# A change to a kernel

A Trainium2 kernel in raw Bass. Each change is traced through the code before it is run; then its result is given, and at the end why.

## The inputs

The reference program's inputs, by name, type and shape:

~~~text
x: float32 [3125, 256]
src: int32 [50000]
dst: int32 [50000]
L0_gnn_W_in: float32 [256, 256]
L0_gnn_b_in: float32 [256]
L0_gnn_W_out: float32 [256, 256]
L0_gnn_b_out: float32 [256]
L1_gnn_W0: float32 [256, 256]
L1_gnn_att_src0: float32 [1, 8, 32]
L1_gnn_att_dst0: float32 [1, 8, 32]
L1_gnn_b0: float32 [256]
L1_gnn_W1: float32 [64, 256]
L1_gnn_att_src1: float32 [1, 1, 64]
L1_gnn_att_dst1: float32 [1, 1, 64]
L1_gnn_b1: float32 [64]
L2_gnn_W: float32 [256, 256]
L2_gnn_att_src: float32 [4, 64]
L2_gnn_att_dst: float32 [4, 64]
L2_gnn_bias: float32 [256]
L3_gnn_weight: float32 [256, 256]
L3_gnn_attn_l: float32 [4, 64]
L3_gnn_attn_r: float32 [4, 64]
~~~

## The kernel

This version passes the check below. Parts that the changes do not touch are left out, as marked.

~~~python
import concourse.bass as bass
from concourse import mybir
from contextlib import ExitStack
F32 = mybir.dt.float32
I32 = mybir.dt.int32
BF16 = mybir.dt.bfloat16
ALU = mybir.AluOpType
ACT = mybir.ActivationFunctionType
AX = mybir.AxisListType
DVE_ENGINE = mybir.EngineType.DVE
PE_ENGINE = mybir.EngineType.PE
N, D, E = 3125, 256, 50000
P = 128
NT = -(-N // P)
NPAD = NT * P
NLAST = N - (NT - 1) * P
ET = -(-E // P)
STEPS = ET + NT - 1
HALF = 4
RING = 8
OHR = 4
# ... lines 22 to 25 left out
TG = -(-ET // P)
PADF = 4096.0
# ... lines 28 to 34 stand in the diff
KSTEPS = 6
BIG = 3.0e38
EPS_LN = 1e-5
CH = 5
def gnn_kernel(nc, x_in, src_in, dst_in, win, b_in, wout, b_out, w0, as0, ad0, b0,
               w2, as2, ad2, b2, w3, al3, ar3, out):
    ctx = ExitStack()
    with ctx:
        def sb(name, shape, dt=F32):
            return ctx.enter_context(nc.sbuf_tensor(name, shape, dt))
# ... lines 45 to 47 left out
        def sem(name):
            s = nc.alloc_semaphore(name=name)
            phase_sems.append(s)
            return s
        def end_phase():
            nc.clear_and_free_semaphores(phase_sems)
            nc.all_engine_barrier()
            phase_sems.clear()
        def dram(name, shape, dt=F32):
            return nc.dram_tensor(name, shape, dt, kind="Internal").ap()
        t_term = dram("t_term", (NPAD, D))
        t_h1 = dram("t_h1", (NPAD, D + 8))
        t_h2 = dram("t_h2", (NPAD, D + 4))
        t_h3 = dram("t_h3", (NPAD, D + 4))
        t_as1 = dram("t_as1", (NPAD, 8))
        t_as2 = dram("t_as2", (NPAD, 4))
        t_al3 = dram("t_al3", (NPAD, 4))
        t_mx1 = dram("t_mx1", (P * RUN, 8))
        t_mx2 = dram("t_mx2", (P * RUN, 4))
        def rows(t):
            return t.rearrange("(b p) d -> p b d", p=P)
        x = sb("x", [P, NT, D])
        feat = sb("feat", [P, NT * SW])
        acc = sb("acc", [P, NT * SW])
# ... lines 72 to 78 stand in the diff
        msg_flat = sb("msg_flat", [P, RING * HALF * SW])
# ... lines 80 to 92 stand in the diff
        score_tab = sb("score_tab", [P, NT * MAXH])
        run_place = sb("run_place", [P, RUNPAD])
        run_tile = sb("run_tile", [P, RUNPAD])
        small_ring = sb("small_ring", [P, MAXPC * MAXH])
# ... lines 97 to 101 left out
        head_src = sb("head_src", [P, NT], I32)
        head_dst = sb("head_dst", [P, NT], I32)
# ... lines 104 to 107 left out
        stat = sb("stat", [P, 4, NT])
        kinv = sb("kinv", [P, KSTEPS])
        ident = sb("ident", [P, P])
# ... lines 111 to 115 left out
        psum_a = pb("psum_a", [P, 4, 512])
        psum_t = pb("psum_t", [P, 2, 512])
        psum_tb = psum_t[:, :, :].bitcast(BF16)
        psum_e = pb("psum_e", [P, 2, 512])
# ... lines 120 to 143 left out
        v_loaded = sem("v_loaded")
# ... lines 145 to 153 left out
        w_copied = sem("w_copied")
        tables_ready = sem("tables_ready")
        with nc.Block() as block:
            @block.sync
            def _(sp):
                sp.wait_ge(pads_set, 5)
                for k, a in enumerate((src_in, dst_in)):
                    full = (TG - 1) * P
# ... lines 162 to 174 left out
                sp.dma_start(prev_i[0:1, 1:RUN], dst_in[0:RUN - 1].rearrange("(p e) -> p e", p=1)).then_inc(runs_loaded, 16)
                sp.dma_start(prev_i[1:P - 1, :], dst_in[RUN - 1:whole - 1].rearrange("(p e) -> p e", e=RUN)).then_inc(runs_loaded, 16)
                sp.dma_start(prev_i[P - 1:P, 0:RLAST], dst_in[whole - 1:E - 1].rearrange("(p e) -> p e", p=1)).then_inc(runs_loaded, 16)
            @block.scalar
            def _(act):
                act.dma_start(wraw[:, 0, :, :], win.rearrange("(k p) n -> p k n", p=P)).then_inc(w_loaded, 16)
                act.dma_start(wraw[:, 1, :, :], wout.rearrange("(k p) n -> p k n", p=P)).then_inc(w_loaded, 16)
                act.dma_start(wraw[:, 2, :, :], w0.rearrange("(k p) n -> p k n", p=P)).then_inc(w_loaded, 16)
# ... lines 183 to 190 stand in the diff
                    act.dma_start(att[:, k, :], a.rearrange("(a n) -> a n", a=1).to_broadcast([P, D])).then_inc(v_loaded, 16)
                act.wait_ge(x_loaded, 32)
# ... lines 193 to 199 stand in the diff
                nc.gpsimd.memset(raw_i[:, 1, :, :], int(PADF)).then_inc(pads_set, 1)
# ... lines 201 to 203 left out
                nc.gpsimd.memset(ident[:, :], 0.0).then_inc(pool_step, 1)
                nc.gpsimd.memset(lower[:, :], 1.0).then_inc(pool_step, 1)
                nc.gpsimd.memset(ones[:, :], 1.0).then_inc(pool_step, 1)
                nc.gpsimd.memset(acc[:, 2048:2048 + 2 * SPAD], 0.0).then_inc(pool_step, 1)
# ... lines 208 to 214 left out
            def _(pe):
                pe.wait_ge(consts_set, 2)
                pe.wait_ge(w_loaded, 48)
                for w in range(3):
                    for k in range(2):
                        for j in range(2):
                            last = nc.tensor.transpose(psum_a[:, w, k * D + j * P:k * D + (j + 1) * P],
# ... lines 222 to 231 left out
            def _(dve):
                done = [0]
                def link(ins):
                    done[0] += 1
                    ins.then_inc(setup_chain, 1)
                    dve.wait_ge(setup_chain, done[0])
# ... lines 238 to 278 left out
                link(V.tensor_scalar(run_cut[:, :], run_cut[:, :], -BIG, None, ALU.mult))
                link(V.tensor_scalar(part_i, run_src[:, :], P - 1, None, ALU.bitwise_and))
                link(V.tensor_copy(run_place[:, :], part_i))
# ... lines 282 to 288 stand in the diff
        def split_thirds(link, V, value, parts):
            for i in range(3):
# ... lines 291 to 339 stand in the diff
            fetched = [sem(f"{name}_fetched{a}") for a in range(RING)]
            idx_copied = sem(name + "_e_idx_copied")
            gate = sem(name + "_e_gate")
# ... lines 343 to 351 left out
            chain = sem(name + "_e_chain")
# ... lines 353 to 378 left out
            with nc.Block() as block:
                if not heads:
                    @block.sync
                    def _(sp):
                        def one(r):
                            for c in range(EC):
                                sp.wait_ge(term_ready, r * EC + c + 1)
                                sp.dma_start(rows(table)[:, c * CH:(c + 1) * CH, :],
                                             feat3[:, c * CH:(c + 1) * CH, 0:D]).then_inc(table_ready, 16)
                        loop_passes(sp, one)
                        sp.wait_ge(table_ready, 16 * EC * passes)
# ... lines 390 to 417 left out
                    def turn(g, a):
                        pe.wait_ge(oh_ready, g + 1)
                        for k in range(HALF):
                            last = nc.tensor.transpose(psum_tb[:, a % 2, k * P:(k + 1) * P], onehot_b(a % OHR, k), ident_b[:, :])
                        last.then_inc(t_done, 1)
# ... lines 423 to 475 left out
                    def copy_turned(g, a):
                        act.wait_ge(t_done, g + 1)
                        nc.scalar.copy(onehot_t[:, a % 2, :, :].rearrange("p k e -> p (k e)"),
                                       psum_tb[:, a % 2, 0:HALF * P]).then_inc(oht_ready, 1)
                    def exp(g, a):
                        act.wait_ge(z_ready, g + 1)
                        nc.scalar.activation(msg[:, a * HALF:(a + 1) * HALF, D:D + heads], z[:, a % 2, :, 0:heads],
                                             ACT.Exp).then_inc(w_ready, 1)
# ... lines 484 to 505 left out
                def _(dve):
# ... lines 507 to 536 left out
                    def one(r):
# ... lines 538 to 579 left out
                        V.tensor_scalar(invdeg[:, :], invdeg[:, :], kinv[:, bass.ds(r, 1)], None, ALU.mult).then_inc(chain, 1)
                        dve.wait_ge(chain, r * ECH + 4)
                        for c in range(EC):
                            b = slice(c * CH, (c + 1) * CH)
                            V.tensor_tensor(feat3[:, b, 0:D], acc3[:, b, 0:D],
                                            invdeg[:, b].unsqueeze(2).to_broadcast([P, CH, D]), ALU.mult).then_inc(term_ready, 1)
                        dve.wait_ge(term_ready, r * EC + EC)
                        V.tensor_tensor(total[:, :, :], total[:, :, :], feat3[:, :, 0:D], ALU.add).then_inc(total_added, 1)
                        dve.wait_ge(table_ready, (r * EC + EC) * 16)
# ... lines 589 to 741 stand in the diff
            pool_from = groups * HALF
            fetched = [sem(f"{name}_mf{a}") for a in range(2)]
            idx_copied = sem(name + "_m_idx")
            gate = sem(name + "_m_gate")
            gate_dve = sem(name + "_m_gate_dve")
# ... lines 747 to 756 left out
            chain = sem(name + "_m_chain")
            scanned = sem(name + "_m_scanned")
            turned = sem(name + "_m_turned")
# ... lines 760 to 772 left out
            QN = NT * nh
# ... lines 774 to 783 left out
            with nc.Block() as block:
# ... lines 785 to 808 left out
                def _(sp):
                    sp.wait_ge(scores_ready, 1)
                    sp.dma_start(t_mx.rearrange("(p j) h -> p (j h)", p=P), scan_s).then_inc(stored, 16)
                    sp.wait_ge(stored, 16)
                @block.tensor
                def _(pe):
                    def turn(g, a):
                        pe.wait_ge(oh_ready, g + 1)
                        for k in range(HALF):
                            last = nc.tensor.transpose(psum_tb[:, a % 2, k * P:(k + 1) * P], onehot_b(a, k), ident_b[:, :])
                        last.then_inc(t_done, 1)
# ... lines 820 to 845 left out
                def _(act):
                    def copy_turned(g, a):
                        act.wait_ge(t_done, g + 1)
                        nc.scalar.copy(onehot_tb[:, a % 2, 0:HALF * P],
                                       psum_tb[:, a % 2, 0:HALF * P]).then_inc(oht_ready, 1)
                    def group(g, a, first):
                        act.wait_ge(spread, g + 2)
                        copy_turned(g + AHEAD, (a + AHEAD) % OHR)
                    copy_turned(0, 0)
                    copy_turned(1, 1)
                    act.wait_ge(spread, 1)
                    copy_turned(2, 2)
                    loop_groups(act, group)
                    act.wait_ge(asked, 1)
                    nc.scalar.activation(wself[:, :, 0:nh], wself[:, :, 0:nh], ACT.Exp).then_inc(answered, 1)
                @block.vector
                def _(dve):
                    V = nc.vector
                    n = [0]
                    def link(ins):
                        n[0] += 1
                        ins.then_inc(chain, 1)
                        dve.wait_ge(chain, n[0])
# ... lines 869 to 872 left out
                    def group(g, a, first):
# ... lines 874 to 884 left out
                        for j in range(2):
                            q3 = ohq[:, b, 2 * j:2 * j + 2, :].unsqueeze(3).to_broadcast([P, 2, NT, nh])
                            V.tensor_tensor(sel[:, b, 2 * j:2 * j + 2, :].rearrange("p k (q h) -> p k q h", h=nh),
                                            psum_a[:, 2 * b + j, 0:2 * QN].rearrange("p (k q h) -> p k q h", k=2, h=nh),
                                            q3, ALU.mult).then_inc(picked if j else picked_half, 1)
                        dve.wait_ge(picked_half, g + 1)
# ... lines 891 to 896 stand in the diff
                    make_onehot(0, 0)
# ... lines 898 to 902 left out
                    for h in range(nh):
                        V.tensor_tensor_scan(scan3[:, :, h], run_cut[:, :], edge3[:, 0:RUN, h], -BIG,
                                             ALU.add, ALU.max).then_inc(chain, 1)
# ... lines 906 to 940 left out
        def last_edges():
            chain = sem("le_chain")
            summed = sem("le_summed")
            with nc.Block() as block:
                @block.tensor
                def _(pe):
                    nc.tensor.matmul(psum_a[:, 0, 0:NT], lower[:, :], deg[:, :], start=True, stop=True).then_inc(summed, 1)
                    nc.tensor.matmul(psum_a[:, 1, 0:NT], ones[:, :], deg[:, :], start=True, stop=True).then_inc(summed, 1)
                @block.vector
                def _(dve):
                    V = nc.vector
                    n = [0]
                    def link(ins):
                        n[0] += 1
                        ins.then_inc(chain, 1)
                        dve.wait_ge(chain, n[0])
# ... lines 957 to 959 left out
                    link(V.tensor_tensor_scan(stat[:, 0, :], stat[:, 3, :], stat[:, 1, :], 0.0, ALU.add, ALU.add))
                    link(V.tensor_tensor(stat[:, 0, :], stat[:, 0, :], stat[:, 3, :], ALU.subtract))
                    link(V.tensor_tensor(stat[:, 0, :], stat[:, 0, :], psum_a[:, 0, 0:NT], ALU.add))
                    link(V.tensor_scalar(stat[:, 0, :], stat[:, 0, :], -1.0, 0.0, ALU.add, ALU.max))
                    link(V.tensor_copy(last_edge[:, :], stat[:, 0, :]))
# ... lines 965 to 1012 stand in the diff
        'L2_gnn_bias', 'L3_gnn_weight', 'L3_gnn_attn_l', 'L3_gnn_attn_r']
# ... lines 1014 to 1030 left out
~~~

## The check

Each version is built for the chip and then run in the instruction-level simulator with its race detector on. The run must end, and the outputs must be finite and agree with the reference within bounds. A version can fail by a data race, a semaphore race, a deadlock, NaN or inf, wrong values, a read of memory that it has not written, or a refusal by the build. The simulator fills memory that was never written with NaN and refuses most reads of bytes that still belong to an earlier tile. The race detector takes semaphore waits and drains, with what follows from them, as order. Queue order serves between TensorE's matmuls and transposes, except in the row-tile case below; on another engine it does not order a compute instruction's write after an earlier compute instruction's read, whatever the distance. It also counts as data races, when nothing orders them, two engines on one PSUM bank and 32-partition quadrant, reads included; two matmuls from different row tiles of one tiling mode into one bank and quadrant; and two Pool instructions in which different Q7 cores both read or both write the same 16 partitions, the cores being counted from each operand's start partition. A wait on an engine's compute instruction covers its earlier compute instructions. Most reads of SBUF or PSUM bytes last written under another tensor's name are refused, padding included.

## Change 1, to the kernel above

~~~diff
--- before.py
+++ after.py
@@ -28,7 +28,7 @@
 RUN = -(-E // P)
 RUNPAD = -(-RUN // 8) * 8
 PTURNS = 4
-MAXPC = 34
+MAXPC = 38
 RLAST = E - (P - 1) * RUN
 MAXH = 8
 SW = D + 2 * MAXH
@@ -72,7 +72,7 @@
         total = sb("total", [P, NT, D])
         feat3 = feat[:, :].rearrange("p (b w) -> p b w", w=SW)
         acc3 = acc[:, :].rearrange("p (b w) -> p b w", w=SW)
-        weights = sb("weights", [P, 5, 2, D])
+        weights = sb("weights", [P, 5, 2, SW])
         wraw = sb("wraw", [P, 3, 2, D])
         bias = sb("bias", [P, 4, D])
         att = sb("att", [P, 6, D])
@@ -80,13 +80,21 @@
         msg = msg_flat[:, :].rearrange("p (s w) -> p s w", w=SW)
         tmp = msg_flat[:, 0:NT * D]
         tmp3 = tmp.rearrange("p (b d) -> p b d", d=D)
+        xs = msg_flat[:, NT * D:(NT + CH) * D].rearrange("p (t d) -> p t d", d=D)
         onehot = sb("onehot", [P, OHR, HALF, P])
+        xt = onehot[:, :, :, :].rearrange("p s k e -> p (s k e)")[:, 0:CH * D].rearrange(
+            "p (t d) -> p t d", d=D)
         onehot_t = sb("onehot_t", [P, 2, HALF, P])
         onehot_tb = onehot_t[:, :, :, :].rearrange("p s k e -> p s (k e)").bitcast(BF16)
         z = sb("z", [P, 2, HALF, MAXH])
         node_ad = sb("node_ad", [P, NT * 2 * MAXH])
         node_ad3 = node_ad[:, :].rearrange("p (b w) -> p b w", w=2 * MAXH)
         score_tab_b = sb("score_tab_b", [P, 3, NT * MAXH], BF16)
+        norm_part = sb("norm_part", [P, CH, 6])
+        mean_var = sb("mean_var", [P, CH, 2])
+        rstd = sb("rstd", [P, CH])
+        shift = sb("shift", [P, CH])
+        rden = sb("rden", [P, CH, MAXH])
         wself = sb("wself", [P, NT, MAXH])
         mx = sb("mx", [P, NT, MAXH])
         idx_ring = sb("idx_ring", [P, max(RING * HALF, MAXPC)], I32)
@@ -183,8 +191,8 @@
                 act.wait_ge(pads_set, 5)
                 act.dma_start(x[:, 0:NT - 1, :], x_in[0:(NT - 1) * P, :].rearrange("(b p) d -> p b d", p=P)).then_inc(x_loaded, 16)
                 act.dma_start(x[0:NLAST, NT - 1, :], x_in[(NT - 1) * P:N, :]).then_inc(x_loaded, 16)
-                act.dma_start(weights[:, 3, :, :], w2.rearrange("(k p) n -> p k n", p=P)).then_inc(v_loaded, 16)
-                act.dma_start(weights[:, 4, :, :], w3.rearrange("(k p) n -> p k n", p=P)).then_inc(v_loaded, 16)
+                act.dma_start(weights[:, 3, :, 0:D], w2.rearrange("(k p) n -> p k n", p=P)).then_inc(v_loaded, 16)
+                act.dma_start(weights[:, 4, :, 0:D], w3.rearrange("(k p) n -> p k n", p=P)).then_inc(v_loaded, 16)
                 for k, a in enumerate((b_in, b_out, b0, b2)):
                     act.dma_start(bias[:, k, :], a.rearrange("(a n) -> a n", a=1).to_broadcast([P, D])).then_inc(v_loaded, 16)
                 for k, a in enumerate((as0, ad0, as2, ad2, al3, ar3)):
@@ -193,7 +201,7 @@
                 act.wait_ge(v_loaded, 192)
                 for w in range(3):
                     act.wait_ge(w_turned, w + 1)
-                    nc.scalar.copy(weights[:, w, :, :], psum_a[:, w, :].rearrange("p (k n) -> p k n", k=2)).then_inc(w_copied, 1)
+                    nc.scalar.copy(weights[:, w, :, 0:D], psum_a[:, w, :].rearrange("p (k n) -> p k n", k=2)).then_inc(w_copied, 1)
             @block.gpsimd
             def _(pool):
                 nc.gpsimd.memset(raw_i[:, 0, :, :], 0).then_inc(pads_set, 1)
@@ -282,7 +290,7 @@
                 link(V.tensor_copy(run_tile[:, :], run_src[:, :]))
                 link(V.tensor_tensor(run_tile[:, :], run_tile[:, :], run_place[:, :], ALU.subtract))
                 link(V.tensor_scalar(run_tile[:, :], run_tile[:, :], 1.0 / P, None, ALU.mult))
-                V.memset(acc[:, 0:16], 0.0).then_inc(tables_ready, 1)
+                V.memset(weights[:, :, :, D:SW], 0.0).then_inc(tables_ready, 1)
                 dve.wait_ge(tables_ready, 1)
         def onehot_b(slot, k):
             return onehot[:, slot, k, :].bitcast(BF16)[:, 1:2 * P:2]
@@ -291,49 +299,239 @@
                 link(V.tensor_copy(parts[i], value))
                 if i < 2:
                     link(V.tensor_tensor(value, value, parts[i], ALU.subtract))
-        def project(name, source, w):
-            staged = sem(name + "_staged")
+        def transposed_at(t):
+            return psum_t[:, t // 2, (t % 2) * D:(t % 2 + 1) * D] if t < 4 else psum_e[:, 1, 0:D]
+        def product_at(t, width):
+            return psum_a[:, t, 0:width] if t < 4 else psum_e[:, 0, 0:width]
+        def linker(eng, chain, c, per_chunk):
+            n = [0]
+            def link(ins):
+                n[0] += 1
+                assert n[0] <= per_chunk
+                ins.then_inc(chain, 1)
+                eng.wait_ge(chain, c * per_chunk + n[0])
+            return link
+        def norm_sums(dve, link, gate, y_tile):
+            V = nc.vector
+            dve.sem_inc(gate, 1)
+            for t in range(CH - 1):
+                V.bn_stats(norm_part[:, t, :], y_tile(t))
+            link(V.bn_stats(norm_part[:, CH - 1, :], y_tile(CH - 1)))
+            dve.sem_inc(gate, 1)
+            for t in range(CH - 1):
+                V.bn_aggr(mean_var[:, t, :], norm_part[:, t, :])
+            link(V.bn_aggr(mean_var[:, CH - 1, :], norm_part[:, CH - 1, :]))
+        def advance(name, kind, w, heads_in=0, heads_out=0, bias_row=0, t_feat=None, t_score=None, score_at=D):
+            norm = kind in ("plain", "elu", "relu")
+            sums = kind in ("elu", "relu")
+            width = SW if norm else D
+            NC = NT // CH
+            xs_ready = sem(name + "_xs_ready")
             turned = sem(name + "_turned")
-            copied = sem(name + "_copied")
+            xt_ready = sem(name + "_xt_ready")
             product = sem(name + "_product")
+            drained = sem(name + "_drained")
+            kept = sem(name + "_kept")
+            stats_ready = sem(name + "_stats_ready")
+            var_ready = sem(name + "_var_ready")
+            root_done = sem(name + "_root_done")
+            branch_ready = sem(name + "_branch_ready")
+            biased = sem(name + "_biased")
+            exp_done = sem(name + "_exp_done")
+            silu_done = sem(name + "_silu_done")
+            chain = sem(name + "_chain")
+            chain_sum = sem(name + "_chain_sum")
             stored = sem(name + "_stored")
-            gate = sem(name + "_gate")
-            stage = acc[:, 0:CH * D]
-            xt = acc[:, CH * D:2 * CH * D]
-            turn = psum_t[:, :, :].rearrange("p a b -> p (a b)")
-            prod = psum_a[:, :, :].rearrange("p a b -> p (a b)")[:, 0:CH * D]
-            src_flat = source[:, :, :].rearrange("p b d -> p (b d)")
-            turn_e = psum_e[:, 0, 0:D]
+            gate_act = sem(name + "_gate_act")
+            gate_dve = sem(name + "_gate_dve")
+            gate_pool = sem(name + "_gate_pool")
+            def chunk(t3, c):
+                return t3[:, bass.ds(c * CH, CH), 0:D]
+            def tile(t3, c, t, n=D):
+                return t3[:, bass.ds(c * CH + t, 1), 0:n].rearrange("p b d -> p (b d)")
             with nc.Block() as block:
+                @block.tensor
+                def _(pe):
+                    with pe.Fori(0, NC) as c:
+                        def turn(t):
+                            pe.wait_ge(xs_ready, c * CH + t + 1)
+                            for k in range(2):
+                                last = nc.tensor.transpose(transposed_at(t)[:, k * P:(k + 1) * P],
+                                                           xs[:, t, k * P:(k + 1) * P], ident[:, :])
+                            last.then_inc(turned, 1)
+                        def multiply(t):
+                            pe.wait_ge(xt_ready, c * CH + t + 1)
+                            pe.wait_ge(drained, c * CH + t + 1)
+                            for k in range(2):
+                                last = nc.tensor.matmul(product_at(t, width), xt[:, t, k * P:(k + 1) * P],
+                                                        weights[:, w, k, 0:width], start=(k == 0), stop=(k == 1))
+                            last.then_inc(product, 1)
+                        turn(0)
+                        for t in range(1, CH):
+                            turn(t)
+                            multiply(t - 1)
+                        multiply(CH - 1)
                 @block.scalar
                 def _(act):
-                    with act.Fori(0, NT // CH) as c:
-                        nc.scalar.copy(stage, src_flat[:, bass.ds(c * (CH * D), CH * D)]).then_inc(staged, 1)
-                        act.wait_ge(turned, c + 1)
-                        nc.scalar.copy(xt[:, 0:4 * D], turn).then_inc(copied, 1)
-                        nc.scalar.copy(xt[:, 4 * D:5 * D], turn_e).then_inc(copied, 1)
-                        act.wait_ge(product, c + 1)
-                        act.sem_inc(gate, 1)
+                    def fill(c, t):
+                        if norm:
+                            if t == 0:
+                                act.wait_ge(var_ready, c + 1)
+                                nc.scalar.activation(rstd[:, :], rstd[:, :], ACT.Sqrt).then_inc(root_done, 1)
+                                act.wait_ge(stats_ready, c + 1)
+                                act.wait_ge(kept, c + 1)
+                                act.sem_inc(gate_act, 1)
+                            nc.scalar.activation(xs[:, t, :], tile(total, c, t), ACT.Identity,
+                                                 bias=shift[:, t:t + 1], scale=rstd[:, t:t + 1]).then_inc(xs_ready, 1)
+                        else:
+                            nc.scalar.copy(xs[:, t, :], tile(x if kind == "in" else total, c, t)).then_inc(xs_ready, 1)
+                    def copy_turned(c, t):
+                        act.wait_ge(turned, c * CH + t + 1)
+                        if not norm:
+                            act.wait_ge(drained, c * CH + t + 1)
+                        act.sem_inc(gate_act, 1)
+                        nc.scalar.copy(xt[:, t, :], transposed_at(t)).then_inc(xt_ready, 1)
+                    def drain(c, t):
+                        act.wait_ge(product, c * CH + t + 1)
+                        act.sem_inc(gate_act, 1)
+                        nc.scalar.copy(tile(feat3, c, t, SW), product_at(t, SW)).then_inc(drained, 1)
+                    def exp(c):
+                        if norm:
+                            act.wait_ge(biased, c + 1)
+                        else:
+                            act.wait_ge(drained, (c + 1) * CH + CH)
+                        act.sem_inc(gate_act, 1)
+                        nc.scalar.activation(chunk(tmp3, c), chunk(total, c), ACT.Exp,
+                                             scale=1.0 if norm else -1.0).then_inc(exp_done, 1)
+                    def one(c, exp_between=False):
+                        for t in range(CH + 2):
+                            if t < CH:
+                                fill(c, t)
+                            if 1 <= t <= CH:
+                                copy_turned(c, t - 1)
+                            if norm and t >= 2:
+                                drain(c, t - 2)
+                            if exp_between and t == 2:
+                                exp(c - 1)
+                    if norm:
+                        act.sem_inc(drained, CH)
+                    if kind == "elu":
+                        exp(0)
+                        with act.Fori(0, NC - 1) as c:
+                            exp(c + 1)
+                            one(c)
+                        one(NC - 1)
+                    elif kind == "in":
+                        one(0)
+                        with act.Fori(1, NC) as c:
+                            one(c, True)
+                        exp(NC - 1)
+                    else:
+                        with act.Fori(0, NC) as c:
+                            one(c)
+                if norm:
+                    @block.gpsimd
+                    def _(pool):
+                        def add_bias(c):
+                            pool.wait_ge(branch_ready, c + 1)
+                            pool.sem_inc(gate_pool, 1)
+                            nc.gpsimd.tensor_tensor(chunk(total, c), chunk(total, c),
+                                                    bias[:, bias_row, :].unsqueeze(1).to_broadcast([P, CH, D]),
+                                                    ALU.add).then_inc(biased, 1)
+                        def keep(c):
+                            pool.wait_ge(xs_ready, c * CH + CH)
+                            pool.sem_inc(gate_pool, 1)
+                            nc.gpsimd.tensor_copy(chunk(x, c), xs[:, :, :]).then_inc(kept, 1)
+                        pool.sem_inc(kept, 1)
+                        if sums:
+                            add_bias(0)
+                            with pool.Fori(0, NC - 1) as c:
+                                add_bias(c + 1)
+                                keep(c)
+                            keep(NC - 1)
+                        else:
+                            with pool.Fori(0, NC) as c:
+                                keep(c)
+                if norm or kind == "in":
+                    @block.sync
+                    def _(sp):
+                        with sp.Fori(0, NC) as c:
+                            if norm:
+                                sp.wait_ge(drained, c * CH + 2 * CH)
+                                sp.dma_start(rows(t_feat)[:, bass.ds(c * CH, CH), :],
+                                             feat3[:, bass.ds(c * CH, CH), 0:D + heads_out]).then_inc(stored, 16)
+                                sp.dma_start(rows(t_score)[:, bass.ds(c * CH, CH), :],
+                                             feat3[:, bass.ds(c * CH, CH), score_at:score_at + heads_out]).then_inc(stored, 16)
+                            else:
+                                sp.wait_ge(silu_done, c + 1)
+                                sp.dma_start(rows(t_feat)[:, bass.ds(c * CH, CH), :], chunk(total, c)).then_inc(stored, 16)
+                        sp.wait_ge(stored, NC * 16 * (2 if norm else 1))
+                @block.vector
+                def _(dve):
+                    V = nc.vector
+                    def drain_biased(c):
                         for t in range(CH):
-                            nc.scalar.copy(feat[:, bass.ds(c * (CH * SW) + t * SW, D)],
-                                           prod[:, t * D:(t + 1) * D]).then_inc(stored, 1)
-                @block.tensor
-                def _(pe):
-                    with pe.Fori(0, NT // CH) as c:
-                        pe.wait_ge(staged, c + 1)
+                            dve.wait_ge(product, c * CH + t + 1)
+                            V.tensor_tensor(tile(total, c, t), product_at(t, D), bias[:, bias_row, :],
+                                            ALU.add).then_inc(drained, 1)
+                    def silu(c):
+                        link = linker(dve, chain, c, 2)
+                        dve.wait_ge(exp_done, c + 1)
+                        link(V.tensor_scalar(chunk(tmp3, c), chunk(tmp3, c), 1.0, None, ALU.add))
+                        dve.sem_inc(gate_dve, 1)
+                        link(V.reciprocal(chunk(tmp3, c), chunk(tmp3, c)))
+                        V.tensor_tensor(chunk(total, c), chunk(total, c), chunk(tmp3, c), ALU.mult).then_inc(silu_done, 1)
+                    def make_branch(c):
+                        link = linker(dve, chain_sum, c, 2)
+                        r = rden[:, :, 0:heads_in]
+                        link(V.tensor_scalar(r, acc3[:, bass.ds(c * CH, CH), D:D + heads_in], 1e-16, None, ALU.add))
+                        link(V.reciprocal(r, r))
                         for t in range(CH):
-                            for k in range(2):
-                                at = (2 * t + k) * P
-                                o = turn[:, at:at + P] if t < 4 else turn_e[:, at - 8 * P:at - 7 * P]
-                                last = nc.tensor.transpose(o, stage[:, at:at + P], ident[:, :])
-                        last.then_inc(turned, 1)
-                        pe.wait_ge(copied, c * 2 + 2)
-                        for t in range(CH):
-                            for k in range(2):
-                                last = nc.tensor.matmul(prod[:, t * D:(t + 1) * D], xt[:, (2 * t + k) * P:(2 * t + k + 1) * P],
-                                                        weights[:, w, k, :], start=(k == 0), stop=(k == 1))
-                        last.then_inc(product, 1)
-                        pe.wait_ge(stored, c * CH + CH)
+                            ins = V.tensor_tensor(tile(total, c, t).rearrange("p (h f) -> p h f", h=heads_in),
+                                                  tile(acc3, c, t).rearrange("p (h f) -> p h f", h=heads_in),
+                                                  rden[:, t, 0:heads_in].unsqueeze(2).to_broadcast([P, heads_in, D // heads_in]), ALU.mult)
+                        ins.then_inc(branch_ready, 1)
+                    def add_and_measure(c):
+                        link = linker(dve, chain, c, {"plain": 4, "relu": 4, "elu": 6}[kind])
+                        y, xc = chunk(total, c), chunk(x, c)
+                        if kind == "elu":
+                            dve.wait_ge(exp_done, c + 1)
+                            link(V.tensor_scalar(chunk(tmp3, c), chunk(tmp3, c), 1.0, -1.0, ALU.min, ALU.add))
+                            link(V.scalar_tensor_tensor(out=y, in0=y, scalar=0.0, in1=chunk(tmp3, c),
+                                                        op0=ALU.max, op1=ALU.add))
+                            link(V.tensor_tensor(y, y, xc, ALU.add))
+                        elif kind == "relu":
+                            dve.wait_ge(biased, c + 1)
+                            link(V.scalar_tensor_tensor(out=y, in0=y, scalar=0.0, in1=xc, op0=ALU.max, op1=ALU.add))
+                        else:
+                            link(V.tensor_tensor(y, y, xc, ALU.add))
+                        norm_sums(dve, link, gate_dve, lambda t: tile(total, c, t))
+                        dve.wait_ge(kept, c + 1)
+                        V.tensor_scalar(rstd[:, :], mean_var[:, :, 1], EPS_LN, None, ALU.add).then_inc(var_ready, 1)
+                        dve.wait_ge(root_done, c + 1)
+                        link(V.reciprocal(rstd[:, :], rstd[:, :]))
+                        V.scalar_tensor_tensor(out=shift[:, :], in0=mean_var[:, :, 0], scalar=-1.0, in1=rstd[:, :],
+                                               op0=ALU.mult, op1=ALU.mult).then_inc(stats_ready, 1)
+                    if not norm:
+                        dve.sem_inc(drained, CH)
+                    if kind == "in":
+                        drain_biased(0)
+                        with dve.Fori(1, NC) as c:
+                            silu(c - 1)
+                            drain_biased(c)
+                        silu(NC - 1)
+                    elif kind == "out":
+                        with dve.Fori(0, NC) as c:
+                            drain_biased(c)
+                    elif sums:
+                        make_branch(0)
+                        with dve.Fori(0, NC - 1) as c:
+                            make_branch(c + 1)
+                            add_and_measure(c)
+                        add_and_measure(NC - 1)
+                    else:
+                        with dve.Fori(0, NC) as c:
+                            add_and_measure(c)
         def edge_pass(name, table, heads, passes):
             width = D + heads if heads else D
             W = D + heads if heads else D + 1
@@ -589,153 +787,10 @@
                         dve.wait_ge(total_added, r + 1)
                     loop_passes(dve, one)
         end_phase()
-        project("in", x, 0)
-        end_phase()
-        c0 = sem("c0")
-        e0_ready = sem("e0_ready")
-        e0_done = sem("e0_done")
-        h0_ready = sem("h0_ready")
-        h0_stored = sem("h0_stored")
-        with nc.Block() as block:
-            @block.vector
-            def _(dve):
-                V = nc.vector
-                V.tensor_tensor(feat3[:, :, 0:D], feat3[:, :, 0:D],
-                                bias[:, 0, :].unsqueeze(1).to_broadcast([P, NT, D]), ALU.add).then_inc(e0_ready, 1)
-                dve.wait_ge(e0_done, 1)
-                V.tensor_scalar(tmp, tmp, 1.0, None, ALU.add).then_inc(c0, 1)
-                dve.wait_ge(c0, 1)
-                V.reciprocal(tmp, tmp).then_inc(c0, 1)
-                dve.wait_ge(c0, 2)
-                V.tensor_tensor(total[:, :, :], feat3[:, :, 0:D], tmp3, ALU.mult).then_inc(h0_ready, 1)
-            @block.scalar
-            def _(act):
-                act.wait_ge(e0_ready, 1)
-                nc.scalar.activation(tmp3, feat3[:, :, 0:D], ACT.Exp, scale=-1.0).then_inc(e0_done, 1)
-            @block.sync
-            def _(sp):
-                sp.wait_ge(h0_ready, 1)
-                sp.dma_start(rows(t_term), total[:, :, :]).then_inc(h0_stored, 16)
-                sp.wait_ge(h0_stored, 16)
+        advance("in", "in", 0, t_feat=t_term)
         end_phase()
         edge_pass("diffuse", t_term, 0, KSTEPS)
         end_phase()
-        def norm_steps(link, ask_act, y):
-            V = nc.vector
-            link(V.tensor_reduce(stat[:, 0, :], y, AX.X, ALU.add))
-            link(V.tensor_scalar(stat[:, 1, :], stat[:, 0, :], 1.0 / D, None, ALU.mult))
-            ask_act(V.tensor_tensor(y, y, stat[:, 1, :].unsqueeze(2).to_broadcast([P, NT, D]), ALU.subtract))
-            link(V.tensor_reduce(stat[:, 2, :], tmp3, AX.X, ALU.add))
-            ask_act(V.tensor_scalar(stat[:, 3, :], stat[:, 2, :], 1.0 / D, EPS_LN, ALU.mult, ALU.add))
-            link(V.reciprocal(stat[:, 0, :], stat[:, 3, :]))
-            link(V.tensor_tensor(x[:, :, :], y, stat[:, 0, :].unsqueeze(2).to_broadcast([P, NT, D]), ALU.mult))
-        def finish(name, kind, nh=0, bias_row=0):
-            chain = sem(name + "_chain")
-            asked = sem(name + "_asked")
-            answered = sem(name + "_answered")
-            stored = sem(name + "_stored")
-            with nc.Block() as block:
-                @block.vector
-                def _(dve):
-                    V = nc.vector
-                    n = [0, 0]
-                    def link(ins):
-                        n[0] += 1
-                        ins.then_inc(chain, 1)
-                        dve.wait_ge(chain, n[0])
-                    def ask_act(ins):
-                        n[1] += 1
-                        ins.then_inc(asked, 1)
-                        dve.wait_ge(answered, n[1])
-                    y = total[:, :, :]
-                    if kind == "linear":
-                        link(V.tensor_tensor(y, feat3[:, :, 0:D], bias[:, 1, :].unsqueeze(1).to_broadcast([P, NT, D]), ALU.add))
-                    elif kind in ("elu", "relu"):
-                        link(V.tensor_scalar(mx[:, :, 0:nh], acc3[:, :, D:D + nh], 1e-16, None, ALU.add))
-                        link(V.reciprocal(mx[:, :, 0:nh], mx[:, :, 0:nh]))
-                        for h in range(nh):
-                            c = D // nh
-                            V.tensor_tensor(y[:, :, h * c:(h + 1) * c], acc3[:, :, h * c:(h + 1) * c],
-                                            mx[:, :, h:h + 1].to_broadcast([P, NT, c]), ALU.mult).then_inc(chain, 1)
-                        n[0] += nh
-                        dve.wait_ge(chain, n[0])
-                        link(V.tensor_tensor(y, y, bias[:, bias_row, :].unsqueeze(1).to_broadcast([P, NT, D]), ALU.add))
-                        if kind == "elu":
-                            ask_act(V.tensor_scalar(tmp3, y, 0.0, None, ALU.min))
-                            link(V.scalar_tensor_tensor(out=y, in0=y, scalar=0.0, in1=tmp3, op0=ALU.max, op1=ALU.add))
-                            link(V.tensor_scalar(y, y, -1.0, None, ALU.add))
-                        else:
-                            link(V.tensor_scalar(y, y, 0.0, None, ALU.max))
-                    else:
-                        zz = mx[:, :, 0:nh]
-                        c = D // nh
-                        link(V.tensor_tensor(zz, zz, acc3[:, :, D:D + nh], ALU.add))
-                        link(V.scalar_tensor_tensor(out=zz, in0=zz, scalar=0.01, in1=zz, op0=ALU.mult, op1=ALU.max))
-                        link(V.tensor_reduce(stat[:, 0, :], zz, AX.X, ALU.max))
-                        ask_act(V.tensor_tensor(zz, zz, stat[:, 0, :].unsqueeze(2).to_broadcast([P, NT, nh]), ALU.subtract))
-                        link(V.tensor_reduce(stat[:, 1, :], zz, AX.X, ALU.add))
-                        link(V.reciprocal(stat[:, 1, :], stat[:, 1, :]))
-                        link(V.tensor_tensor(zz, zz, stat[:, 1, :].unsqueeze(2).to_broadcast([P, NT, nh]), ALU.mult))
-                        for h in range(nh):
-                            V.tensor_tensor(tmp3[:, :, h * c:(h + 1) * c], acc3[:, :, h * c:(h + 1) * c],
-                                            mx[:, :, h:h + 1].to_broadcast([P, NT, c]), ALU.mult).then_inc(chain, 1)
-                        n[0] += nh
-                        dve.wait_ge(chain, n[0])
-                        link(V.tensor_tensor(tmp3[:, :, 0:2 * c], tmp3[:, :, 0:2 * c], tmp3[:, :, 2 * c:4 * c], ALU.add))
-                        link(V.tensor_tensor(tmp3[:, :, 0:c], tmp3[:, :, 0:c], tmp3[:, :, c:2 * c], ALU.add))
-                        link(V.tensor_tensor(y.rearrange("p b (h c) -> p b h c", h=nh),
-                                             x[:, :, :].rearrange("p b (h c) -> p b h c", h=nh),
-                                             tmp3[:, :, 0:c].unsqueeze(2).to_broadcast([P, NT, nh, c]), ALU.add))
-                    if kind != "edges":
-                        link(V.tensor_tensor(y, y, x[:, :, :], ALU.add))
-                    norm_steps(link, ask_act, y)
-                    V.memset(stat[:, 1, :], 0.0).then_inc(asked, 1)
-                @block.scalar
-                def _(act):
-                    k = 0
-                    if kind == "elu":
-                        k += 1
-                        act.wait_ge(asked, k)
-                        nc.scalar.activation(tmp3, tmp3, ACT.Exp).then_inc(answered, 1)
-                    if kind == "edges":
-                        k += 1
-                        act.wait_ge(asked, k)
-                        nc.scalar.activation(mx[:, :, 0:nh], mx[:, :, 0:nh], ACT.Exp).then_inc(answered, 1)
-                    act.wait_ge(asked, k + 1)
-                    nc.scalar.activation(tmp3, total[:, :, :], ACT.Square).then_inc(answered, 1)
-                    act.wait_ge(asked, k + 2)
-                    nc.scalar.activation(stat[:, 3, :], stat[:, 3, :], ACT.Sqrt).then_inc(answered, 1)
-                    if kind == "edges":
-                        act.wait_ge(asked, k + 3)
-                        act.dma_start(out[0:(NT - 1) * P, :].rearrange("(b p) d -> p b d", p=P), x[:, 0:NT - 1, :]).then_inc(stored, 16)
-                        act.dma_start(out[(NT - 1) * P:N, :], x[0:NLAST, NT - 1, :]).then_inc(stored, 16)
-                        act.wait_ge(stored, 32)
-        def coefficients(name, nh, att_s, att_d, t_feat, t_score, right_in_table=False):
-            chain = sem(name + "_cf_chain")
-            ready = sem(name + "_cf_ready")
-            stored = sem(name + "_cf_stored")
-            c = D // nh
-            src_score = mx[:, :, 0:nh]
-            dst_score = node_ad3[:, :, 0:nh]
-            with nc.Block() as block:
-                @block.vector
-                def _(dve):
-                    V = nc.vector
-                    n = [0]
-                    def link(ins):
-                        n[0] += 1
-                        ins.then_inc(chain, 1)
-                        dve.wait_ge(chain, n[0])
-                    for row, sink in ((att_s, src_score), (att_d, dst_score)):
-                        link(V.tensor_tensor(tmp3, feat3[:, :, 0:D], att[:, row, :].unsqueeze(1).to_broadcast([P, NT, D]), ALU.mult))
-                        link(V.tensor_reduce(sink, tmp3.rearrange("p b (h c) -> p b h c", h=nh), AX.X, ALU.add))
-                    V.tensor_copy(feat3[:, :, D:D + nh], dst_score if right_in_table else src_score).then_inc(ready, 1)
-                @block.sync
-                def _(sp):
-                    sp.wait_ge(ready, 1)
-                    sp.dma_start(rows(t_feat), feat3[:, :, 0:D + nh]).then_inc(stored, 16)
-                    sp.dma_start(rows(t_score), mx[:, :, 0:nh]).then_inc(stored, 16)
-                    sp.wait_ge(stored, 32)
         def maxima(name, nh, t_score, t_mx, groups):
             pool_cols = (RUNPAD - groups * HALF) // PTURNS
             assert pool_cols <= MAXPC and groups % OHR == 0
@@ -891,6 +946,7 @@
                         dve.wait_ge(picked, g + 1)
                         V.tensor_reduce(edge3[:, bass.ds(g * HALF, HALF), :],
                                         sel[:, b, :, :].rearrange("p k (q h) -> p k h q", h=nh), AX.X, ALU.add).then_inc(selected, 1)
+                    V.tensor_copy(node_ad3[:, :, 0:nh], feat3[:, :, D + MAXH:D + MAXH + nh])
                     link(V.tensor_copy(tab.rearrange("p (q h) -> p q h", h=nh), src_score))
                     split_thirds(link, V, tab, [score_tab_b[:, j, 0:QN] for j in range(3)])
                     V.memset(stat[:, 3, :], 0.0).then_inc(tab_ready, 1)
@@ -965,48 +1021,114 @@
                     link(V.tensor_scalar(no_edge[:, :], deg[:, :], 0.0, None, ALU.is_gt))
                     link(V.tensor_scalar(no_edge[:, :], no_edge[:, :], 2.0, -1.0, ALU.mult, ALU.add))
                     link(V.tensor_scalar(no_edge[:, :], no_edge[:, :], BIG, None, ALU.mult))
-        project("out", total, 1)
-        end_phase()
-        finish("norm0", "linear")
-        end_phase()
+                    for w, nh, rows_of in ((2, 8, (0, 1)), (3, 4, (2, 3)), (4, 4, (5, 4))):
+                        prod = tmp[:, 0:2 * D].rearrange("p (k d) -> p k d", k=2)
+                        for place, row in enumerate(rows_of):
+                            link(V.tensor_tensor(prod, weights[:, w, :, 0:D],
+                                                 att[:, row, :].unsqueeze(1).to_broadcast([P, 2, D]), ALU.mult))
+                            link(V.tensor_reduce(weights[:, w, :, D + place * MAXH:D + place * MAXH + nh],
+                                                 prod.rearrange("p k (h f) -> p k h f", h=nh), AX.X, ALU.add))
+        def top():
+            got = sem("top_got")
+            asked = sem("top_asked")
+            answered = sem("top_answered")
+            stats_ready = sem("top_stats_ready")
+            var_ready = sem("top_var_ready")
+            root_done = sem("top_root_done")
+            scaled = sem("top_scaled")
+            chain = sem("top_chain")
+            stored = sem("top_stored")
+            gate_act = sem("top_gate_act")
+            gate_dve = sem("top_gate_dve")
+            nh = 4
+            f = D // nh
+            NC = NT // CH
+            with nc.Block() as block:
+                @block.gpsimd
+                def _(pool):
+                    for b in range(NT):
+                        pool.indirect_dma_start(out=acc3[:, b, 0:D + nh], out_offset=None, in_=t_h3[:, :],
+                                                in_offset=bass.IndirectOffsetOnAxis(ap=head_dst[:, b:b + 1], axis=0)).then_inc(got, 16)
+                        pool.indirect_dma_start(out=mx[:, b, 0:nh], out_offset=None, in_=t_al3[:, :],
+                                                in_offset=bass.IndirectOffsetOnAxis(ap=head_src[:, b:b + 1], axis=0)).then_inc(got, 16)
+                    pool.wait_ge(got, 2 * NT * 16)
+                @block.vector
+                def _(dve):
+                    V = nc.vector
+                    for c in range(NC):
+                        link = linker(dve, chain, c, 13)
+                        b = slice(c * CH, (c + 1) * CH)
+                        zz = mx[:, b, 0:nh]
+                        y = total[:, b, :]
+                        top1, sum1 = stat[:, 0, b], stat[:, 1, b]
+                        dve.wait_ge(got, 2 * CH * 16 * (c + 1))
+                        link(V.tensor_tensor(zz, zz, acc3[:, b, D:D + nh], ALU.add))
+                        link(V.scalar_tensor_tensor(out=zz, in0=zz, scalar=0.01, in1=zz, op0=ALU.mult, op1=ALU.max))
+                        link(V.tensor_reduce(top1, zz, AX.X, ALU.max))
+                        V.tensor_tensor(zz, zz, top1.unsqueeze(2).to_broadcast([P, CH, nh]), ALU.subtract).then_inc(asked, 1)
+                        dve.wait_ge(answered, c + 1)
+                        link(V.tensor_reduce(sum1, zz, AX.X, ALU.add))
+                        link(V.reciprocal(sum1, sum1))
+                        link(V.tensor_tensor(zz, zz, sum1.unsqueeze(2).to_broadcast([P, CH, nh]), ALU.mult))
+                        for h in range(nh):
+                            ins = V.tensor_tensor(tmp3[:, b, h * f:(h + 1) * f], acc3[:, b, h * f:(h + 1) * f],
+                                                  mx[:, b, h:h + 1].to_broadcast([P, CH, f]), ALU.mult)
+                        link(ins)
+                        link(V.tensor_tensor(tmp3[:, b, 0:2 * f], tmp3[:, b, 0:2 * f], tmp3[:, b, 2 * f:4 * f], ALU.add))
+                        link(V.tensor_tensor(tmp3[:, b, 0:f], tmp3[:, b, 0:f], tmp3[:, b, f:2 * f], ALU.add))
+                        for h in range(nh):
+                            ins = V.tensor_tensor(y[:, :, h * f:(h + 1) * f], x[:, b, h * f:(h + 1) * f],
+                                                  tmp3[:, b, 0:f], ALU.add)
+                        link(ins)
+                        norm_sums(dve, link, gate_dve, lambda t: total[:, c * CH + t, :])
+                        if c > 0:
+                            dve.wait_ge(scaled, c)
+                        V.tensor_scalar(rstd[:, :], mean_var[:, :, 1], EPS_LN, None, ALU.add).then_inc(var_ready, 1)
+                        dve.wait_ge(root_done, c + 1)
+                        link(V.reciprocal(rstd[:, :], rstd[:, :]))
+                        V.scalar_tensor_tensor(out=shift[:, :], in0=mean_var[:, :, 0], scalar=-1.0, in1=rstd[:, :],
+                                               op0=ALU.mult, op1=ALU.mult).then_inc(stats_ready, 1)
+                @block.scalar
+                def _(act):
+                    for c in range(NC):
+                        act.wait_ge(asked, c + 1)
+                        zz = mx[:, c * CH:(c + 1) * CH, 0:nh]
+                        nc.scalar.activation(zz, zz, ACT.Exp).then_inc(answered, 1)
+                        act.wait_ge(var_ready, c + 1)
+                        nc.scalar.activation(rstd[:, :], rstd[:, :], ACT.Sqrt).then_inc(root_done, 1)
+                        act.wait_ge(stats_ready, c + 1)
+                        for t in range(CH):
+                            ins = nc.scalar.activation(x[:, c * CH + t, :], total[:, c * CH + t, :], ACT.Identity,
+                                                       bias=shift[:, t:t + 1], scale=rstd[:, t:t + 1])
+                        ins.then_inc(scaled, 1)
+                @block.sync
+                def _(sp):
+                    for c in range(NC):
+                        sp.wait_ge(scaled, c + 1)
+                        full = CH if c < NC - 1 else CH - 1
+                        sp.dma_start(out[c * CH * P:(c * CH + full) * P, :].rearrange("(b p) d -> p b d", p=P),
+                                     x[:, c * CH:c * CH + full, :]).then_inc(stored, 16)
+                    sp.dma_start(out[(NT - 1) * P:N, :], x[0:NLAST, NT - 1, :]).then_inc(stored, 16)
+                    sp.wait_ge(stored, (NC + 1) * 16)
         last_edges()
         end_phase()
-        project("gat1", x, 2)
-        end_phase()
-        coefficients("gat1", 8, 0, 1, t_h1, t_as1)
-        end_phase()
-        maxima("gat1", 8, t_as1, t_mx1, 64)
+        advance("out", "out", 1, bias_row=1)
+        end_phase()
+        advance("norm0", "plain", 2, heads_out=8, t_feat=t_h1, t_score=t_as1)
+        end_phase()
+        maxima("gat1", 8, t_as1, t_mx1, 60)
         end_phase()
         edge_pass("gat1", t_h1, 8, 1)
         end_phase()
-        finish("norm1", "elu", 8, 2)
-        end_phase()
-        project("gat2", x, 3)
-        end_phase()
-        coefficients("gat2", 4, 2, 3, t_h2, t_as2)
-        end_phase()
-        maxima("gat2", 4, t_as2, t_mx2, 72)
+        advance("norm1", "elu", 3, heads_in=8, heads_out=4, bias_row=2, t_feat=t_h2, t_score=t_as2)
+        end_phase()
+        maxima("gat2", 4, t_as2, t_mx2, 64)
         end_phase()
         edge_pass("gat2", t_h2, 4, 1)
         end_phase()
-        finish("norm2", "relu", 4, 3)
-        end_phase()
-        project("top", x, 4)
-        end_phase()
-        coefficients("top", 4, 4, 5, t_h3, t_al3, right_in_table=True)
-        end_phase()
-        top_got = sem("top_got")
-        with nc.Block() as block:
-            @block.gpsimd
-            def _(pool):
-                for b in range(NT):
-                    pool.indirect_dma_start(out=acc3[:, b, 0:D + 4], out_offset=None, in_=t_h3[:, :],
-                                            in_offset=bass.IndirectOffsetOnAxis(ap=head_dst[:, b:b + 1], axis=0)).then_inc(top_got, 16)
-                    pool.indirect_dma_start(out=mx[:, b, 0:4], out_offset=None, in_=t_al3[:, :],
-                                            in_offset=bass.IndirectOffsetOnAxis(ap=head_src[:, b:b + 1], axis=0)).then_inc(top_got, 16)
-                pool.wait_ge(top_got, 2 * NT * 16)
-        end_phase()
-        finish("norm3", "edges", 4)
+        advance("norm2", "relu", 4, heads_in=4, heads_out=4, bias_row=3, t_feat=t_h3, t_score=t_al3, score_at=D + MAXH)
+        end_phase()
+        top()
         end_phase()
 _INS = ['x', 'src', 'dst', 'L0_gnn_W_in', 'L0_gnn_b_in', 'L0_gnn_W_out', 'L0_gnn_b_out', 'L1_gnn_W0',
         'L1_gnn_att_src0', 'L1_gnn_att_dst0', 'L1_gnn_b0', 'L2_gnn_W', 'L2_gnn_att_src', 'L2_gnn_att_dst',
~~~

### Trace

1. The diff, hunk by hunk.
 - `MAXPC` goes from 34 to 38.
 - `weights` rows widen from D = 256 to SW = 272.
 - New views: `xs` inside `msg_flat`, `xt` inside `onehot`. New buffers: `norm_part`, `mean_var`, `rstd`, `shift`, `rden`.
 - The weight DMAs and ACT copies now write columns `0:D`. The setup memset moves from `acc[:, 0:16]` to `weights[:, :, :, D:SW]`.
 - `project` becomes `advance`, a pipeline over five tiles per chunk. It uses `psum_t` and `psum_e` bank 1 for transposes, `psum_a` and `psum_e` bank 0 for products, and many new semaphores.
 - `finish` and `coefficients` go.
 - `maxima` gains a `tensor_copy` into `node_ad3`.
 - `last_edges` folds attention vectors into the extra weight columns.
 - `top` replaces the last gather and `finish`. Group counts become 60 and 64.

2. Group constants. RUN = ceil(50000/128) = 391 and RUNPAD = 392. For gat1, (392 − 240)/4 = 38, which is ≤ MAXPC = 38, and 60 % 4 = 0. For gat2, (392 − 256)/4 = 34, and 64 % 4 = 0. Both asserts hold.

3. Views. NT = 25 and CH = 5, so `xs` covers elements 6400 to 7680 of `msg_flat`, which has 8 * 4 * 272 = 8704. `tmp` ends at 6400, so the two are disjoint. `xt` takes 1280 of the 2048 elements of `onehot`. SBUF growth is about 1.1 KiB. The total cannot be formed, because several allocations are left out.

4. Extra weight columns. Do the memset of `weights[:, :, :, D:SW]` and the loads collide? The loads and ACT copies stop at column 256 and the memset begins there. The bytes are disjoint, and `tables_ready` covers the memset. `last_edges` then writes the used columns for w = 2, 3, 4 under linked steps. Whether a reader needed the dropped `acc[:, 0:16]` memset lies in lines that are left out.

5. `advance("in")` is the first new phase. Could its counts stall? DVE starts with `dve.sem_inc(drained, CH)`, so `drained` is 5. In chunk 0, `copy_turned` and `multiply` wait for t + 1, at most 5, so they pass. In chunk 1 tile 0 the wait is for 6, which is the first `drain_biased` of chunk 0. In the last chunk, c = 24/5 rounded down = 4, tile 4 waits for 25, which is 5 plus 20 drains, all of earlier chunks. `exp(c - 1)` waits for c * 5 + 5, again the drains of earlier chunks. No cycle appears.

6. Reuse of `xs` and `xt` over chunks. `fill(c + 1, t)` follows ACT's wait for `turned` at c * 5 + 5, so PE has finished reading `xs`. A write of `xt[:, t]` waits for that tile's previous drain, which itself waited for the product, so the old matmul has read it. These close.

7. PSUM places. `transposed_at(t)` is `psum_t[:, t // 2, (t % 2) * D:(t % 2 + 1) * D]` for t < 4. `psum_t` is `[P, 2, 512]`, and the fp32 transposes need 512 * 4 = 2048 bytes per row of it, one bank. So tiles 0 and 1 occupy bytes 0 to 1023 and 1024 to 2047 of one bank, tiles 2 and 3 share the next, and tile 4 is alone in `psum_e` bank 1. Products for t = 0 to 3 each have a bank of `psum_a`, and tile 4's is `psum_e` bank 0.

8. Is PE kept out of the bank while ACT reads a neighbouring tile? Chunk 0 by hand:
 - ACT, t = 0: `fill(0, 0)` sets `xs_ready` to 1.
 - PE: `turn(0)` passes, writes the first half of bank 0 of `psum_t`, and sets `turned` to 1.
 - ACT, t = 1: `fill(0, 1)` sets `xs_ready` to 2. Then `copy_turned(0, 0)` waits for `turned` at 1 and `drained` at 1, both reached, and reads the first half of that bank.
 - PE: `turn(1)` needs only `xs_ready` at 2, and writes the second half of the same bank. It comes before `multiply(0)`, so the wait for `xt_ready` at 1, the one that would show the copy finished, stands after it.
 No wait puts `turn(1)` after `copy_turned(0)`. In the other direction, the copy waits for `turned` at 1 and not 2. The two accesses are therefore unordered.

9. Could `gate_act` order them? `act.sem_inc(gate_act, 1)` is an increment on ACT, and no printed PE line waits for it. `fill(0, 1)` precedes the copy in ACT's queue, so waiting for the fill says nothing about the copy. `drained` is at 5 from DVE and PE does not test it in `turn`. Nothing closes the question.

10. Do disjoint columns excuse it? The accesses cover all 128 partitions, hence the same four quadrants. The Trainium skill's PSUM page says that a TensorE write beside a ScalarE read in one bank and 32-partition quadrant collides even at disjoint columns, and that a guard goes by bank and quadrant, not by address. The check counts such a pair as a data race.

11. The pattern recurs. For t = 3, `turn(3)` needs `xs_ready` at 4, while `copy_turned(2)` follows that fill and reads the other half of `psum_t` bank 1. `turn(2)` against `copy_turned(1)` uses different banks, and so does `turn(4)` against `copy_turned(3)`. In a middle chunk, c = 2, tiles 0 and 1 meet again with `xs_ready` at 12 and `turned` at 11. Every kind of `advance` shares the PE loop, so each phase has it.

12. Remaining places, briefly. In `norm` kinds, ACT drains bank t − 2 while PE multiplies into t − 1, in separate banks. `kept` starts at 1 and both its waiters ask for c + 1, so no stall. The `node_ad3` copy in `maxima` has no increment of its own, but the next linked DVE step's wait covers it. In `top`, unlinked instructions in each head loop are covered by the linked last one. `src_score` in `maxima` is defined in lines left out.

13. Ranking. The `psum_t` bank shared by `turn(1)` and `copy_turned(0)` lies in the first chunk of the first new phase, and the two become ready at nearly the same moment, on release by `fill(0, 1)`. No stall comes before it. The forecast is a data race by PSUM bank conflict between PE's transposes and ACT's copies.

Verdict before the run: it fails with a data race (chance of passing: 5 in 100).

### Result

The version failed with a data race.

~~~text
PsumBankConflict: PSUM bank conflict (core 0): Activation READ(psum_t) and the earlier PE WRITE(psum_t) both use PSUM bank 4, partitions 0-31, and nothing orders them: the earlier instruction is PE instruction #25 and engine Activation is only synchronized with PE instructions through #23.
Prior Instruction I-496 :  PE Matmult out=[dt.float32@psum_t_set+384:[[1024, 128], [1, 128]]] in=[dt.float32@ident_set:[[128, 128], [1, 128]], dt.float32@msg_flat_set+6784:[[8704, 128], [1, 128]]] start_tensor_calc=True stop_tensor_calc=True is_transpose=True tile_size=(128, 128) tile_position=(0, 0)  update:S[in_turned]++1
Current Instruction I-541 : ACT TensorCopy out=[dt.float32@onehot_set:[[2048, 128], [1, 256]]] in=[dt.float32@psum_t_set:[[1024, 128], [1, 256]]]  update:S[in_xt_ready]++1
~~~

## Trying a fix

Steps 7, 8 and 10 found it. `turn(1)` is PE #25, writing `psum_t_set+384` in bank 4; ACT's `copy_turned(0, 0)` reads that bank knowing PE only through #23. Alternating banks supplies order through `multiply`'s `xt_ready` wait. Also mended: `rden` rewritten unwaited after `make_branch(0)`, and `top` counting unordered DMAs on `got`.

~~~diff
--- before.py
+++ after.py
@@ -301,5 +301,5 @@
                     link(V.tensor_tensor(value, value, parts[i], ALU.subtract))
         def transposed_at(t):
-            return psum_t[:, t // 2, (t % 2) * D:(t % 2 + 1) * D] if t < 4 else psum_e[:, 1, 0:D]
+            return psum_t[:, t % 2, 0:D]
         def product_at(t, width):
             return psum_a[:, t, 0:width] if t < 4 else psum_e[:, 0, 0:width]
@@ -526,4 +526,5 @@
                     elif sums:
                         make_branch(0)
+                        dve.wait_ge(branch_ready, 1)
                         with dve.Fori(0, NC - 1) as c:
                             make_branch(c + 1)
@@ -1030,5 +1031,5 @@
                                                  prod.rearrange("p k (h f) -> p k h f", h=nh), AX.X, ALU.add))
         def top():
-            got = sem("top_got")
+            got = [sem(f"top_got{c}") for c in range(NT // CH)]
             asked = sem("top_asked")
             answered = sem("top_answered")
@@ -1049,8 +1050,9 @@
                     for b in range(NT):
                         pool.indirect_dma_start(out=acc3[:, b, 0:D + nh], out_offset=None, in_=t_h3[:, :],
-                                                in_offset=bass.IndirectOffsetOnAxis(ap=head_dst[:, b:b + 1], axis=0)).then_inc(got, 16)
+                                                in_offset=bass.IndirectOffsetOnAxis(ap=head_dst[:, b:b + 1], axis=0)).then_inc(got[b // CH], 16)
                         pool.indirect_dma_start(out=mx[:, b, 0:nh], out_offset=None, in_=t_al3[:, :],
-                                                in_offset=bass.IndirectOffsetOnAxis(ap=head_src[:, b:b + 1], axis=0)).then_inc(got, 16)
-                    pool.wait_ge(got, 2 * NT * 16)
+                                                in_offset=bass.IndirectOffsetOnAxis(ap=head_src[:, b:b + 1], axis=0)).then_inc(got[b // CH], 16)
+                    for c in range(NC):
+                        pool.wait_ge(got[c], 2 * CH * 16)
                 @block.vector
                 def _(dve):
@@ -1062,5 +1064,5 @@
                         y = total[:, b, :]
                         top1, sum1 = stat[:, 0, b], stat[:, 1, b]
-                        dve.wait_ge(got, 2 * CH * 16 * (c + 1))
+                        dve.wait_ge(got[c], 2 * CH * 16)
                         link(V.tensor_tensor(zz, zz, acc3[:, b, D:D + nh], ALU.add))
                         link(V.scalar_tensor_tensor(out=zz, in0=zz, scalar=0.01, in1=zz, op0=ALU.mult, op1=ALU.max))
~~~

`turn(t + 2)` follows `multiply(t)`, which waits for the copy of tile t; across chunks `multiply(CH - 1)` covers tile 4, so each `psum_t` bank has one user at a time. No wait is added to PE, so no new stall appears there. `top` needs four more semaphores, and each chunk counts 160. The remaining risk is a hidden fault in later phases, such as what `src_score` reads in left-out lines. Chance of passing: 77 in 100.

The patched version passed the check.

The pass bears out the bank alternation: the patch cures the fault, and `turn(2)` to `turn(4)` already stood behind the `multiply` waits that now guard their banks, so PE keeps the order and the waits that the change gave it. `psum_e` bank 1 goes unused in `advance`. The wait for `branch_ready` and the semaphores per chunk in `top` rest on the code; no run tested either alone. The patched version was not run on a chip.

## Why change 1 failed

The deciding rule, from the check and the Trainium skill's PSUM page, goes by bank and quadrant, disjoint columns included. The old `project` packed banks too, but one `turned` followed all of a chunk's transposes, and PE waited for both copies before going on. That page measures error 1004 and mostly wrong reads when such accesses overlap, so a run on the chip can give wrong results.

The trace in hindsight. The forecast before the first run was right, and step 8 decided it: "No wait puts `turn(1)` after `copy_turned(0)`". Step 4's doubt about the dropped `acc` memset and step 12's about `src_score` rested on left-out lines; the patched version passed with both as the change left them. Step 12 passed over two more spots, which the failing run did not report. `make_branch(1)` rewrites `rden` with no wait after `make_branch(0)` read it, likely a race under the check. In `top`, one `got` counted DMAs of several chunks, and a later DMA's increments are ordered neither after the wait nor after the increments it counts. The patched version mends both.

To carry over. When a per-batch handshake becomes a per-tile pipeline, check which tiles share a PSUM bank and quadrant: a wait for one tile's transposes does not keep the next tile's write out of the bank and quadrant being read, disjoint columns or not.
